# A change to a kernel

A Trainium2 kernel in raw Bass. Each change is traced through the code before it is run; then its result is given, and at the end why.

## The inputs

From the reference program:

~~~python
kernel_name = 'mk_prb_d1_jaxref_r8_c1e1c4'
~~~

The reference program's inputs, by name, type and shape:

~~~text
L0_attn_x: float32 [4, 512, 128]
L0_attn_Wq: float32 [128, 128]
L0_attn_Wk: float32 [128, 128]
L0_attn_Wv: float32 [128, 128]
L0_attn_Wo: float32 [128, 128]
L0_attn_W_down_kv: float32 [128, 32]
L0_attn_W_up_k: float32 [32, 128]
L0_attn_W_up_v: float32 [32, 128]
L0_ffn_Wr: float32 [8, 128]
L0_ffn_br: float32 [8]
L0_ffn_W1: float32 [8, 512, 128]
L0_ffn_b1: float32 [8, 512]
L0_ffn_W2: float32 [8, 128, 512]
L0_ffn_b2: float32 [8, 128]
L0_ffn_ln_w: float32 [128]
L0_ffn_ln_b: float32 [128]
~~~

## The kernel

This version passes the check below.

~~~python
import concourse.bass as bass
from concourse import mybir
from contextlib import ExitStack
fp32 = mybir.dt.float32
bf16 = mybir.dt.bfloat16
i32 = mybir.dt.int32
ALU = mybir.AluOpType
ACT = mybir.ActivationFunctionType
AX = mybir.AxisListType
P = 128
B, S, D = 4, 512, 128
HEADS, HD = 16, 8
LATENT = 32
EXPERTS, F = 8, 512
QT = S // P
TILES = B * QT
PAIRS = B * HEADS
FC = F // P
CLAMP = 10000.0
SCALE = 1.0 / (float(D) ** 0.5 + 1e-8)
SLOTS = 2
SAFE = 64.0
GROUP = 4
GROUPS = PAIRS // GROUP
UNITS = 2 * PAIRS
QUADS = UNITS // GROUP
PARTS = 3
PRODUCTS = [(0, 0), (0, 1), (1, 0), (0, 2), (2, 0), (1, 1)]
VW = HD + 1
def build(nc, x, wq, wk, wv, wo, w_down, w_up_k, w_up_v, w_router, b_router, w1, b1, w2, b2, ln_w, ln_b,
          decay, identity, fold, mend, head_ones, out):
    with ExitStack() as ctx:
        def sb(name, shape, dt=fp32):
            return ctx.enter_context(nc.sbuf_tensor(name, shape, dt))
        def sem(name):
            return ctx.enter_context(nc.semaphore(name))
        x_sb = sb("x_sb", [P, TILES, D])
        xn = x_sb
        xnT = sb("xnT", [D, TILES * P])
        wq_sb, wk_sb, wv_sb, wo_sb = (sb(n, [D, D]) for n in ("wq_sb", "wk_sb", "wv_sb", "wo_sb"))
        wq_cols = sb("wq_cols", [D, D])
        wdown_sb = sb("wdown_sb", [D, LATENT])
        wup_sb = sb("wup_sb", [LATENT, 2, D])
        wkvT_sb = sb("wkvT_sb", [D, D])
        wlatT_sb = sb("wlatT_sb", [LATENT, D])
        wrec_sb = sb("wrec_sb", [D, 2, D])
        wr_sb = sb("wr_sb", [EXPERTS, D])
        wrT_sb = sb("wrT_sb", [D, EXPERTS])
        rows_sb = sb("rows_sb", [1, EXPERTS + 2 * D])
        rows_bc = sb("rows_bc", [P, EXPERTS + 2 * D])
        ones_row = sb("ones_row", [1, P])
        b1_sb = sb("b1_sb", [EXPERTS * FC, P])
        b1T_sb = sb("b1T_sb", [P, EXPERTS * FC])
        b2_sb = sb("b2_sb", [EXPERTS, D])
        w_raw = sb("w_raw", [P, 2, EXPERTS * FC, P])
        w1_sb, w2_sb = w_raw[:, 0], w_raw[:, 1]
        probs_fast = w_raw[:].rearrange("p a b c -> p (a b c)").rearrange("p (q g n) -> p q g n", q=2, g=GROUP)
        w1T = sb("w1T", [D, EXPERTS * FC, P])
        w2T = sb("w2T", [P, EXPERTS * FC, D])
        ident = sb("ident", [P, P])
        stats = sb("stats", [P, TILES, 6])
        mv = sb("mv", [P, TILES, 2])
        std = sb("std", [P, TILES])
        rstd = sb("rstd", [P, TILES])
        newton = sb("newton", [P, 3, TILES])
        logits = sb("logits", [P, TILES, EXPERTS])
        rank = sb("rank", [P, TILES, EXPERTS])
        first = sb("first", [P, TILES, EXPERTS])
        second = sb("second", [P, TILES, EXPERTS])
        pick = sb("pick", [P, TILES, EXPERTS])
        top = sb("top", [P, 8, TILES])
        cw = sb("cw", [P, TILES, EXPERTS])
        qT_sb = sb("qT_sb", [D, TILES * P])
        kT_sb = sb("kT_sb", [D, TILES * P])
        v_sb = sb("v_sb", [P, TILES, HEADS, VW])
        attn = qT_sb[:].rearrange("p (t h d) -> p t h d", t=TILES, h=HEADS)
        fold_sb = sb("fold_sb", [P, 2, S])
        mend_sb = [sb(f"mend_sb{half}", [P, 2, (2 * half + 2) * P]) for half in range(2)]
        ones_f = sb("ones_f", [P, HEADS])
        ones_b = sb("ones_b", [P, HEADS], bf16)
        squares = sb("squares", [P, 2, S], bf16)
        square_sums = sb("square_sums", [P, 2 * B])
        finite = sb("finite", [P, 2 * B])
        all_finite = sb("all_finite", [P, 1])
        norm_max = sb("norm_max", [HEADS, B, 2])
        bound = sb("bound", [HEADS, B])
        bound_max = sb("bound_max", [HEADS, 1])
        verdict = sb("verdict", [1, 4])
        flag = sb("flag", [1, 1], i32)
        folded = sb("folded", [P, S])
        parts = sb("parts", [P, 2, PARTS, S], bf16)
        out_heads = sb("out_heads", [P, S])
        inv_fast = sb("inv_fast", [P, QT, GROUP, 1])
        stacked = sb("stacked", [P, 2, 2, HEADS, S], bf16)
        q_rows, k_rows = stacked[:, 0], stacked[:, 1]
        words = stacked[:].rearrange("p a b h s -> p (a b h s)").bitcast(fp32)
        spot = [0]
        def over(n, size, part=P):
            a = words[0:part, spot[0]:spot[0] + n * size].rearrange("p (n s) -> p n s", n=n)
            spot[0] += n * size
            return a
        decay_sb = over(QT, S)
        q_head, k_head = over(SLOTS, S, HD), over(SLOTS, S, HD)
        clipped, decayed, probs, probsT = (over(SLOTS, S) for _ in range(4))
        spot[0] = 0
        hidden = over(2 * FC, S).rearrange("p (a c) s -> p a c s", a=2)
        cwT = over(TILES, P, EXPERTS)
        x_again = over(TILES, D)
        z = over(TILES, D)
        row_max = sb("row_max", [P, SLOTS])
        neg_max = sb("neg_max", [P, SLOTS])
        row_sum = sb("row_sum", [P, SLOTS])
        inv_sum = sb("inv_sum", [P, SLOTS])
        acc = xn
        attnT = kT_sb[:].rearrange("p (t f) -> p t f", t=TILES)
        ps = ctx.enter_context(nc.psum_tensor("ps", [P, 8, 512], fp32))
        q_scr = nc.dram_tensor("q_scr", (PAIRS, HD, S), fp32, kind="Internal").ap()
        k_scr = nc.dram_tensor("k_scr", (PAIRS, HD, S), fp32, kind="Internal").ap()
        x_in = [sem(f"x_in{b}") for b in range(B)]
        small_in, w1_in, w2_in, decay_in = sem("small_in"), sem("w1_in"), sem("w2_in"), sem("decay_in")
        scratch_out, stored = sem("scratch_out"), sem("stored")
        head_in = [sem(f"head_in{u}") for u in range(SLOTS)]
        dve, gen_step = sem("dve_step"), sem("gen_step")
        ones_set, kv_sum, var_ready, std_ready, xn_ready = (
            sem(n) for n in ("ones_set", "kv_sum", "var_ready", "std_ready", "xn_ready"))
        prep_psum, prep_copied = sem("prep_psum"), sem("prep_copied")
        xnT_psum, xnT_ready = sem("xnT_psum"), sem("xnT_ready")
        wT_psum, wT_ready = sem("wT_psum"), sem("wT_ready")
        proj_psum, qk_ready, v_ready, logits_ready = (
            sem(n) for n in ("proj_psum", "qk_ready", "v_ready", "logits_ready"))
        gap_ready, gap_exp = sem("gap_ready"), sem("gap_exp")
        scores_ready, scores_read, max_ready, probs_ready = (
            sem(n) for n in ("scores_ready", "scores_read", "max_ready", "probs_ready"))
        probsT_psum, probsT_ready, attn_psum, attn_read = (
            sem(n) for n in ("probsT_psum", "probsT_ready", "attn_psum", "attn_read"))
        cw_ready, cwT_psum, cwT_ready, bias_psum, acc_ready = (
            sem(n) for n in ("cw_ready", "cwT_psum", "cwT_ready", "bias_psum", "acc_ready"))
        x_back = sem("x_back")
        const_in, zeroed, v_ones = sem("const_in"), sem("zeroed"), sem("v_ones")
        squares_ready, norms_psum, norms_read, checks_ready, checks_psum, flag_ready = (
            sem(n) for n in ("squares_ready", "norms_psum", "norms_read", "checks_ready", "checks_psum", "flag_ready"))
        parts_ready = sem("parts_ready")
        rows_in = [sem(f"rows_in{u}") for u in range(2)]
        pool_step = sem("pool_step")
        fast_scores, fast_fixed, fast_probs, fast_used, fast_out, fast_heads, fast_outT, fast_done = (
            sem(n) for n in ("fast_scores", "fast_fixed", "fast_probs", "fast_used", "fast_out", "fast_heads",
                             "fast_outT", "fast_done"))
        fast_step, after_step = sem("fast_step"), sem("after_step")
        hidden_psum, hidden_ready, y_psum, y_read = (
            sem(n) for n in ("hidden_psum", "hidden_ready", "y_psum", "y_read"))
        attnT_psum, attnT_ready, wo_psum, z_var, z_std, out_ready = (
            sem(n) for n in ("attnT_psum", "attnT_ready", "wo_psum", "z_var", "z_std", "out_ready"))
        w_groups = 2 * EXPERTS
        def head_rows(ap, b):
            return ap[:, b * S:(b + 1) * S]
        def split(eng, waiter, then, b, sides):
            waiter.wait_ge(const_in, 48)
            for side in sides:
                kept = (qT_sb, kT_sb)[side]
                buf = folded[:]
                waiter.wait_ge(qk_ready, 2 * b + side + 1)
                if b:
                    waiter.wait_ge(rows_in[(b - 1) % 2], len(PRODUCTS) * 2 * 16 * ((b - 1) // 2 + 1))
                then(eng.tensor_tensor(buf, kept[:, b * S:(b + 1) * S], fold_sb[:, side, :], ALU.mult))
                then(eng.tensor_copy(parts[:, side, 0, :], buf), parts_ready)
                then(eng.tensor_tensor(buf, buf, parts[:, side, 0, :], ALU.subtract))
                then(eng.tensor_copy(parts[:, side, 1, :], buf), parts_ready)
                then(eng.tensor_tensor(parts[:, side, 2, :], buf, parts[:, side, 1, :],
                                       ALU.subtract), parts_ready)
        block = ctx.enter_context(nc.Block())
        @block.gpsimd
        def _(pool):
            steps = [0]
            def then(ins, signal=None):
                if signal is None:
                    steps[0] += 1
                    ins.then_inc(pool_step, 1)
                    pool.wait_ge(pool_step, steps[0])
                else:
                    ins.then_inc(signal, 1)
                    done[0] += 1
                    pool.wait_ge(signal, done[0])
            done = [2 * PARTS]
            nc.gpsimd.memset(stacked[:], 0.0).then_inc(zeroed, 1)
            nc.gpsimd.memset(v_sb[:, :, :, HD:VW], 1.0).then_inc(v_ones, 1)
            pool.wait_ge(parts_ready, 2 * PARTS)
            split(nc.gpsimd, pool, then, 1, (0, 1))
            pool.wait_ge(flag_ready, 1)
            fast = pool.value_load(flag[0:1, 0:1], min_val=0, max_val=1)
            with pool.If(fast == 1):
                for b in range(2, B):
                    split(nc.gpsimd, pool, then, b, (0, 1))
        @block.sync
        def _(sp):
            for b in range(B):
                sp.dma_start(x_sb[:, b * QT:(b + 1) * QT, :],
                             x[b].rearrange("(t p) d -> p t d", p=P)).then_inc(x_in[b], 16)
            for dst, src in ((ident[:], identity), (wk_sb[:], wk), (wv_sb[:], wv), (wq_sb[:], wq),
                             (wdown_sb[:], w_down), (wup_sb[:, 0, :], w_up_k), (wup_sb[:, 1, :], w_up_v),
                             (wr_sb[:], w_router), (wo_sb[:], wo),
                             (b1_sb[:], b1.rearrange("e (c p) -> (e c) p", p=P)), (b2_sb[:], b2),
                             (rows_sb[0:1, 0:EXPERTS], b_router.rearrange("(a n) -> a n", a=1)),
                             (rows_sb[0:1, EXPERTS:EXPERTS + D], ln_w.rearrange("(a n) -> a n", a=1)),
                             (rows_sb[0:1, EXPERTS + D:], ln_b.rearrange("(a n) -> a n", a=1)), (ones_f[:], head_ones)):
                sp.dma_start(dst, src).then_inc(small_in, 16)
            sp.dma_start(fold_sb[:], fold).then_inc(const_in, 16)
            for half in range(2):
                sp.dma_start(mend_sb[half][:], mend[2 * half * P:(2 * half + 2) * P, 0:(2 * half + 2) * P]
                             .rearrange("(t p) q -> p t q", p=P)).then_inc(const_in, 16)
            sp.dma_start(w1_sb, w1.rearrange("e (c p) h -> p (e c) h", p=P)).then_inc(w1_in, 16)
            sp.dma_start(w2_sb.rearrange("p (e c) f -> p e (c f)", c=FC),
                         w2.rearrange("e h f -> h e f")).then_inc(w2_in, 16)
            sp.wait_ge(zeroed, 1)
            def stack_rows(b):
                for side in range(2):
                    for part in range(PARTS):
                        sp.wait_ge(parts_ready, (b * 2 + side) * PARTS + part + 1)
                        for n, product in enumerate(PRODUCTS):
                            if product[side] == part:
                                sp.dma_start(stacked[n * HD:(n + 1) * HD, side, b % 2, :, :],
                                             parts[:, side, part, :]).then_inc(rows_in[b % 2], 16)
            stack_rows(0)
            stack_rows(1)
            sp.wait_ge(flag_ready, 1)
            fast = sp.value_load(flag[0:1, 0:1], min_val=0, max_val=1)
            for b in range(2):
                sp.wait_ge(rows_in[b], len(PRODUCTS) * 2 * 16)
            with sp.If(fast == 1):
                for b in range(2, B):
                    sp.wait_ge(fast_scores, (b - 1) * UNITS // B)
                    stack_rows(b)
            with sp.Else():
                sp.dma_start(decay_sb, decay.rearrange("(t p) k -> p t k", p=P)).then_inc(decay_in, 16)
                for sc, src in ((q_scr, qT_sb), (k_scr, kT_sb)):
                    for b in range(B):
                        sp.dma_start(sc[b * HEADS:(b + 1) * HEADS].rearrange("h d s -> d h s"),
                                     head_rows(src, b)).then_inc(scratch_out, 16)
                sp.wait_ge(scratch_out, 2 * B * 16)
                def load_head(pair, u):
                    sp.dma_start(q_head[:, u:u + 1, :], q_scr[bass.ds(pair, 1)].rearrange("a d s -> d a s")).then_inc(head_in[u], 16)
                    sp.dma_start(k_head[:, u:u + 1, :], k_scr[bass.ds(pair, 1)].rearrange("a d s -> d a s")).then_inc(head_in[u], 16)
                for u in range(SLOTS):
                    load_head(u, u)
                with sp.Fori(0, PAIRS // SLOTS - 1) as m:
                    n = m * SLOTS
                    for u in range(SLOTS):
                        sp.wait_ge(scores_ready, (n + (u + 1)) * QT)
                        load_head(n + (SLOTS + u), u)
            sp.wait_ge(cwT_psum, 1)
            for b in range(B):
                sp.dma_start(x_again[:, b * QT:(b + 1) * QT, :], x[b].rearrange("(t p) d -> p t d", p=P)).then_inc(x_back, 16)
            for t in range(TILES):
                sp.wait_ge(out_ready, t + 1)
                sp.dma_start(out[t // QT, (t % QT) * P:(t % QT + 1) * P, :], z[:, t, :]).then_inc(stored, 16)
            sp.wait_ge(stored, TILES * 16)
        @block.tensor
        def _(pe):
            pe.wait_ge(small_in, 15 * 16)
            pe.wait_ge(ones_set, 1)
            nc.tensor.transpose(ps[:, 0, 0:EXPERTS], wr_sb[:], ident[0:EXPERTS, 0:EXPERTS])
            nc.tensor.transpose(ps[:, 0, 8:40], b1_sb[:], ident[0:32, 0:32]).then_inc(prep_psum, 1)
            nc.tensor.matmul(ps[:, 1, 0:EXPERTS + 2 * D], ones_row[:], rows_sb[:], start=True, stop=True).then_inc(prep_psum, 1)
            pe.wait_ge(kv_sum, 1)
            nc.tensor.transpose(ps[:, 2, 0:D], wk_sb[:], ident[:]).then_inc(prep_psum, 1)
            pe.wait_ge(prep_copied, 3)
            nc.tensor.matmul(ps[0:LATENT, 3, 0:D], wdown_sb[:], wkvT_sb[:], start=True, stop=True).then_inc(prep_psum, 1)
            pe.wait_ge(prep_copied, 4)
            nc.tensor.matmul(ps[:, 5, 0:2 * D], wlatT_sb[:], wup_sb[:].rearrange("l a d -> l (a d)"),
                             start=True, stop=True).then_inc(prep_psum, 1)
            pe.wait_ge(prep_copied, 5)
            for b in range(B):
                pe.wait_ge(xn_ready, (b + 1) * QT)
                for t in range(QT):
                    last = nc.tensor.transpose(ps[:, b, t * P:(t + 1) * P], xn[:, b * QT + t, :], ident[:])
                last.then_inc(xnT_psum, 1)
            def norms(b):
                pe.wait_ge(squares_ready, 2 * (b + 1))
                if b:
                    pe.wait_ge(norms_read, b)
                for side in range(2):
                    last = nc.tensor.matmul(ps[0:HEADS, side, :], ones_b[:], squares[:, side, :], start=True, stop=True)
                last.then_inc(norms_psum, 1)
            for b in range(B):
                tok = slice(b * S, (b + 1) * S)
                pe.wait_ge(xnT_ready, b + 1)
                if b:
                    pe.wait_ge(qk_ready, 2 * b)
                    pe.wait_ge(v_ready, b)
                    pe.wait_ge(logits_ready, b)
                nc.tensor.matmul(ps[:, 4, :], wq_cols[:], xnT[:, tok], start=True, stop=True)
                nc.tensor.matmul(ps[:, 5, :], wrec_sb[:, 0, :], xnT[:, tok], start=True, stop=True)
                for t in range(QT):
                    tile = xnT[:, (b * QT + t) * P:(b * QT + t + 1) * P]
                    nc.tensor.matmul(ps[:, 6, t * D:(t + 1) * D], tile, wrec_sb[:, 1, :], start=True, stop=True)
                for t in range(QT):
                    tile = xnT[:, (b * QT + t) * P:(b * QT + t + 1) * P]
                    last = nc.tensor.matmul(ps[:, 7, t * EXPERTS:(t + 1) * EXPERTS], tile, wrT_sb[:], start=True, stop=True)
                last.then_inc(proj_psum, 1)
                if b:
                    norms(b - 1)
            norms(B - 1)
            pe.wait_ge(checks_ready, 1)
            nc.tensor.transpose(ps[0:1, 2, 0:P], all_finite[:], ident[:])
            nc.tensor.transpose(ps[0:1, 2, P:P + HEADS], bound_max[:], ident[0:HEADS, 0:HEADS]).then_inc(checks_psum, 1)
            for g in range(w_groups):
                src, loaded = (w1_sb, w1_in) if g < EXPERTS else (w2_sb, w2_in)
                pe.wait_ge(loaded, 16)
                if g == 0:
                    pe.wait_ge(norms_read, B)
                    pe.wait_ge(flag_ready, 1)
                if g >= 4:
                    pe.wait_ge(wT_ready, g - 3)
                for c in range(FC):
                    last = nc.tensor.transpose(ps[:, g % 4, c * P:(c + 1) * P],
                                               src[:, (g % EXPERTS) * FC + c, :], ident[:])
                last.then_inc(wT_psum, 1)
            pe.wait_ge(wT_ready, w_groups)
            pe.wait_ge(qk_ready, 2 * B)
            pe.wait_ge(v_ready, B)
            fast = pe.value_load(flag[0:1, 0:1], min_val=0, max_val=1)
            with pe.If(fast == 1):
                def scores(n):
                    group, half, g = n // (2 * GROUP), n // GROUP % 2, n % GROUP
                    b, h = divmod(group * GROUP + g, HEADS)
                    if n % (UNITS // B) == 0:
                        pe.wait_ge(rows_in[b % 2], (b // 2 + 1) * len(PRODUCTS) * 2 * 16)
                    if n >= 2:
                        pe.wait_ge(fast_probs, n - 1)
                    for k in range(2):
                        keys = (2 * half + k) * P
                        last = nc.tensor.matmul(ps[:, 2 * (n % 2) + k, :], k_rows[:, b % 2, h, keys:keys + P],
                                                q_rows[:, b % 2, h, :], start=True, stop=True)
                    last.then_inc(fast_scores, 1)
                def outputs(quad, k):
                    group, half = divmod(quad, 2)
                    tile = 2 * half + k
                    if k == 0:
                        pe.wait_ge(fast_probs, (quad + 1) * GROUP)
                    if tile == 0 and group:
                        pe.wait_ge(fast_heads, group)
                    for g in range(GROUP):
                        b, h = divmod(group * GROUP + g, HEADS)
                        last = nc.tensor.matmul(ps[32 * g:32 * g + VW, 4, :], v_sb[:, b * QT + tile, h, :],
                                                probs_fast[:, quad % 2, g, k * S:(k + 1) * S],
                                                start=(tile == 0), stop=(tile == QT - 1))
                    if k == 1:
                        last.then_inc(fast_used, 1)
                def turn(group):
                    pe.wait_ge(fast_heads, group + 1)
                    if group:
                        pe.wait_ge(fast_done, group)
                    for t in range(QT):
                        last = nc.tensor.transpose(ps[:, 5, t * P:(t + 1) * P], out_heads[:, t * P:(t + 1) * P], ident[:])
                    last.then_inc(fast_outT, 1)
                pe.wait_ge(v_ones, 1)
                scores(0)
                scores(1)
                for n in range(2, UNITS + 4):
                    if n < UNITS:
                        scores(n)
                    quad, at = divmod(n - 1 - GROUP, GROUP)
                    if 0 <= quad < QUADS and at < 2:
                        outputs(quad, at)
                    if quad >= 1 and quad % 2 == 0 and at == 2:
                        turn(quad // 2 - 1)
                turn(GROUPS - 1)
                pe.wait_ge(fast_done, GROUPS)
            with pe.Else():
                def scores(pair, u, t):
                    s = t % SLOTS
                    nc.tensor.matmul(ps[:, s, :], q_head[:, u, t * P:(t + 1) * P], k_head[:, u, :],
                                     start=True, stop=True).then_inc(scores_ready, 1)
                def transposes(s):
                    for k in range(QT):
                        last = nc.tensor.transpose(ps[:, 2 + s, k * P:(k + 1) * P], probs[:, s, k * P:(k + 1) * P], ident[:])
                    last.then_inc(probsT_psum, 1)
                def outputs(b, h, s):
                    for k in range(QT):
                        last = nc.tensor.matmul(ps[:, 4 + s, 0:HD], probsT[:, s, k * P:(k + 1) * P],
                                                v_sb[:, bass.ds(b * QT + k, 1), bass.ds(h, 1), 0:HD], start=(k == 0), stop=(k == QT - 1))
                    last.then_inc(attn_psum, 1)
                with pe.Fori(0, B) as b, pe.Fori(0, HEADS // SLOTS) as m:
                    n = b * HEADS + m * SLOTS
                    for u in range(SLOTS):
                        pe.wait_ge(head_in[u], (n * 16 + 32))
                        for t in range(QT):
                            s = t % SLOTS
                            step = (n + u) * QT + t
                            if u or t >= SLOTS:
                                pe.wait_ge(scores_read, step - 1)
                            else:
                                pe.wait_ge(scores_read, (n + u) * QT + (t - t % SLOTS))
                            scores(n + u, u, t)
                            pe.wait_ge(probs_ready, step + 1)
                            transposes(s)
                            pe.wait_ge(probsT_ready, step + 1)
                            outputs(b, m * SLOTS + u, s)
                pe.wait_ge(attn_read, PAIRS * QT)
            pe.wait_ge(cw_ready, 1)
            for g in range(4):
                for t in range(4):
                    last = nc.tensor.transpose(ps[0:EXPERTS, g, t * P:(t + 1) * P], cw[:, g * 4 + t, :], ident[:])
            last.then_inc(cwT_psum, 1)
            pe.wait_ge(cwT_ready, 1)
            for g in range(4):
                for t in range(4):
                    last = nc.tensor.matmul(ps[:, g, t * D:(t + 1) * D], cwT[:, g * 4 + t, :], b2_sb[:], start=True, stop=True)
            last.then_inc(bias_psum, 1)
            pe.wait_ge(acc_ready, 1)
            with pe.Fori(0, B) as b:
                for e in range(EXPERTS):
                    for c in range(FC):
                        pe.wait_ge(hidden_ready, b * (EXPERTS * FC) + max(e - 1, 0) * FC + (c + 1 if e else 0))
                        nc.tensor.matmul(ps[:, c, :], w1T[:, e * FC + c, :], xnT[:, bass.ds(b * S, S)],
                                         start=True, stop=True).then_inc(hidden_psum, 1)
                    pe.wait_ge(hidden_ready, b * (EXPERTS * FC) + (e + 1) * FC)
                    pe.wait_ge(y_read, b * EXPERTS + max(e - 1, 0))
                    for c in range(FC):
                        for t in range(QT):
                            last = nc.tensor.matmul(ps[:, 4 + e % 2, t * D:(t + 1) * D],
                                                    hidden[:, e % 2, c, t * P:(t + 1) * P], w2T[:, e * FC + c, :],
                                                    start=(c == 0 and t == 0), stop=(c == FC - 1 and t == QT - 1),
                                                    skip_group_check=True)
                    last.then_inc(y_psum, 1)
            for b in range(B):
                for t in range(QT):
                    last = nc.tensor.transpose(ps[:, b, t * P:(t + 1) * P],
                                               attn[:, b * QT + t, :, :].rearrange("p h d -> p (h d)"), ident[:])
                last.then_inc(attnT_psum, 1)
            pe.wait_ge(y_read, B * EXPERTS)
            for b in range(B):
                pe.wait_ge(attnT_ready, b + 1)
                for t in range(QT):
                    last = nc.tensor.matmul(ps[:, 4 + b, t * D:(t + 1) * D], attnT[:, b * QT + t, :], wo_sb[:],
                                            start=True, stop=True)
                last.then_inc(wo_psum, 1)
        @block.scalar
        def _(act):
            act.wait_ge(var_ready, 1)
            nc.scalar.activation(std[:], newton[:, 0, :], ACT.Sqrt).then_inc(std_ready, 1)
            for b in range(B):
                act.wait_ge(xnT_psum, b + 1)
                nc.scalar.copy(xnT[:, b * S:(b + 1) * S], ps[:, b, :]).then_inc(xnT_ready, 1)
            for b in range(B):
                tok = slice(b * S, (b + 1) * S)
                act.wait_ge(proj_psum, b + 1)
                if b:
                    act.wait_ge(norms_psum, b)
                for side, (kept, scale) in enumerate(((qT_sb, SCALE), (kT_sb, 1.0))):
                    nc.scalar.activation(squares[:, side, :], ps[:, 4 + side, :], ACT.Square, scale=scale,
                                         accum_out=square_sums[:, 2 * b + side:2 * b + side + 1]).then_inc(squares_ready, 1)
                    nc.scalar.mul(kept[:, tok], ps[:, 4 + side, :], scale).then_inc(qk_ready, 1)
            for g in range(0, w_groups):
                dst = w1T if g < EXPERTS else w2T
                act.wait_ge(wT_psum, g + 1)
                nc.scalar.copy(dst[:, (g % EXPERTS) * FC:(g % EXPERTS + 1) * FC, :],
                               ps[:, g % 4, :].rearrange("p (c f) -> p c f", c=FC)).then_inc(wT_ready, 1)
            act.wait_ge(gap_ready, 1)
            nc.scalar.activation(top[:, 5, :], top[:, 4, :], ACT.Exp).then_inc(gap_exp, 1)
            act.wait_ge(flag_ready, 1)
            fast = act.value_load(flag[0:1, 0:1], min_val=0, max_val=1)
            with act.If(fast == 1):
                for n in range(UNITS):
                    quad, g = divmod(n, GROUP)
                    act.wait_ge(fast_fixed, n + 1)
                    if quad >= 2 and g == 0:
                        act.wait_ge(fast_used, quad - 1)
                    nc.scalar.activation(probs_fast[:, quad % 2, g, :].rearrange("p (k q) -> p k q", k=2),
                                         ps[:, 2 * (n % 2):2 * (n % 2) + 2, :], ACT.Exp).then_inc(fast_probs, 1)
            with act.Else():
                with act.Fori(0, PAIRS) as n:
                    for t in range(QT):
                        s = t % SLOTS
                        step = n * QT + t
                        act.wait_ge(max_ready, step + 1)
                        nc.scalar.activation(probs[:, s, :], decayed[:, s, :], ACT.Exp, bias=neg_max[:, s:s + 1],
                                             accum_out=row_sum[:, s:s + 1]).then_inc(probs_ready, 1)
                        act.wait_ge(probsT_psum, step + 1)
                        nc.scalar.copy(probsT[:, s, :], ps[:, 2 + s, :]).then_inc(probsT_ready, 1)
            with act.Fori(0, B) as b:
                for e in range(EXPERTS):
                    act.wait_ge(y_psum, b * EXPERTS + max(e - 1, 0))
                    for c in range(FC):
                        act.wait_ge(hidden_psum, b * (EXPERTS * FC) + (e * FC + c + 1))
                        nc.scalar.activation(hidden[:, e % 2, c, :], ps[:, c, :], ACT.Gelu,
                                             bias=b1T_sb[:, e * FC + c:e * FC + c + 1]).then_inc(hidden_ready, 1)
            for b in range(B):
                act.wait_ge(attnT_psum, b + 1)
                nc.scalar.copy(attnT[:, b * QT:(b + 1) * QT, :], ps[:, b, :].rearrange("p (t f) -> p t f", t=QT)).then_inc(attnT_ready, 1)
            act.wait_ge(z_var, 1)
            nc.scalar.activation(std[:], newton[:, 0, :], ACT.Sqrt).then_inc(z_std, 1)
        @block.vector
        def _(v):
            steps = [0]
            split_done = [0]
            def then(ins, signal=None):
                if signal is None:
                    steps[0] += 1
                    ins.then_inc(dve, 1)
                    v.wait_ge(dve, steps[0])
                else:
                    ins.then_inc(signal, 1)
                    split_done[0] += 1
                    v.wait_ge(signal, split_done[0])
            def refine_rstd(var, eps, waits, signal, done):
                then(nc.vector.tensor_scalar(newton[:, 0, :], var, eps, None, ALU.add))
                nc.vector.tensor_copy(newton[:, 1, :], newton[:, 0, :]).then_inc(signal, 1)
                v.wait_ge(done, 1)
                then(nc.vector.reciprocal(rstd[:], std[:]))
                then(nc.vector.tensor_tensor(newton[:, 2, :], rstd[:], rstd[:], ALU.mult))
                then(nc.vector.tensor_tensor(newton[:, 2, :], newton[:, 2, :], newton[:, 0, :], ALU.mult))
                then(nc.vector.tensor_scalar(newton[:, 2, :], newton[:, 2, :], -0.5, 1.5, ALU.mult, ALU.add))
                then(nc.vector.tensor_tensor(rstd[:], rstd[:], newton[:, 2, :], ALU.mult))
            nc.vector.memset(ones_row[:], 1.0).then_inc(ones_set, 1)
            then(nc.vector.memset(ps[:, 4, :], 0.0))
            for e in range(EXPERTS):
                last = nc.vector.memset(rank[:, :, e:e + 1], float(EXPERTS - e))
            then(last)
            for b in range(B):
                v.wait_ge(x_in[b], 16)
                for t in range(b * QT, (b + 1) * QT):
                    last = nc.vector.bn_stats(stats[:, t, :], x_sb[:, t, :])
            then(last)
            for t in range(TILES):
                last = nc.vector.bn_aggr(mv[:, t, :], stats[:, t, :])
            then(last)
            refine_rstd(mv[:, :, 1], 1e-5, None, var_ready, std_ready)
            for t in range(TILES):
                nc.vector.tensor_scalar(xn[:, t, :], x_sb[:, t, :], mv[:, t, 0:1], rstd[:, t:t + 1],
                                        ALU.subtract, ALU.mult).then_inc(xn_ready, 1)
            v.wait_ge(small_in, 15 * 16)
            nc.vector.tensor_tensor(wk_sb[:], wk_sb[:], wv_sb[:], ALU.add).then_inc(kv_sum, 1)
            then(nc.vector.tensor_copy(wq_cols[:].rearrange("p (d h) -> p d h", h=HEADS),
                                       wq_sb[:].rearrange("p (h d) -> p d h", d=HD)))
            then(nc.vector.tensor_copy(ones_b[:], ones_f[:]))
            v.wait_ge(prep_psum, 1)
            nc.vector.tensor_copy(wrT_sb[:], ps[:, 0, 0:EXPERTS])
            nc.vector.tensor_copy(b1T_sb[:], ps[:, 0, 8:40]).then_inc(prep_copied, 1)
            v.wait_ge(prep_psum, 2)
            nc.vector.tensor_copy(rows_bc[:], ps[:, 1, 0:EXPERTS + 2 * D]).then_inc(prep_copied, 1)
            v.wait_ge(prep_psum, 3)
            nc.vector.tensor_copy(wkvT_sb[:], ps[:, 2, 0:D]).then_inc(prep_copied, 1)
            v.wait_ge(prep_psum, 4)
            nc.vector.tensor_copy(wlatT_sb[:], ps[0:LATENT, 3, 0:D]).then_inc(prep_copied, 1)
            v.wait_ge(prep_psum, 5)
            then(nc.vector.tensor_copy(wrec_sb[:, 0, :].rearrange("p (d h) -> p d h", h=HEADS),
                                       ps[:, 5, 0:D].rearrange("p (h d) -> p d h", d=HD)))
            nc.vector.tensor_copy(wrec_sb[:, 1, :], ps[:, 5, D:2 * D]).then_inc(prep_copied, 1)
            def norm_maxima(b):
                v.wait_ge(norms_psum, b + 1)
                nc.vector.tensor_reduce(norm_max[:, b, :], ps[0:HEADS, 0:2, :], AX.X, ALU.max).then_inc(norms_read, 1)
            def check_range():
                v.wait_ge(squares_ready, 2 * B)
                then(nc.vector.tensor_scalar(finite[:], square_sums[:], 1e30, None, ALU.is_le))
                v.wait_ge(norms_read, B)
                then(nc.vector.tensor_reduce(all_finite[:], finite[:], AX.X, ALU.min))
                then(nc.vector.tensor_tensor(bound[:], norm_max[:, :, 0], norm_max[:, :, 1], ALU.mult))
                nc.vector.tensor_reduce(bound_max[:], bound[:], AX.X, ALU.max).then_inc(checks_ready, 1)
                v.wait_ge(checks_psum, 1)
                then(nc.vector.tensor_reduce(verdict[:, 0:1], ps[0:1, 2, 0:P], AX.X, ALU.min))
                then(nc.vector.tensor_reduce(verdict[:, 1:2], ps[0:1, 2, P:P + HEADS], AX.X, ALU.max))
                then(nc.vector.tensor_scalar(verdict[:, 2:3], verdict[:, 1:2], SAFE * SAFE, None, ALU.is_le))
                nc.vector.tensor_tensor(flag[:], verdict[:, 2:3], verdict[:, 0:1], ALU.mult).then_inc(flag_ready, 1)
            for b in range(B):
                v.wait_ge(proj_psum, b + 1)
                nc.vector.tensor_copy(v_sb[:, b * QT:(b + 1) * QT, :, 0:HD],
                                      ps[:, 6, :].rearrange("p (k h d) -> p k h d", k=QT, h=HEADS)).then_inc(v_ready, 1)
                nc.vector.tensor_tensor(logits[:, b * QT:(b + 1) * QT, :],
                                        ps[:, 7, 0:QT * EXPERTS].rearrange("p (t e) -> p t e", t=QT),
                                        rows_bc[:, None, 0:EXPERTS].to_broadcast([P, QT, EXPERTS]), ALU.add).then_inc(logits_ready, 1)
                if b:
                    norm_maxima(b - 1)
                if b == 0:
                    split(nc.vector, v, then, 0, (0, 1))
            norm_maxima(B - 1)
            check_range()
            v.wait_ge(logits_ready, B)
            def top_one(values, largest, onehot):
                ranks = top[:, 2, :]
                then(nc.vector.tensor_reduce(largest, values, AX.X, ALU.max))
                then(nc.vector.tensor_tensor(pick[:], values, largest.unsqueeze(2).to_broadcast([P, TILES, EXPERTS]), ALU.is_equal))
                then(nc.vector.tensor_tensor(pick[:], pick[:], rank[:], ALU.mult))
                then(nc.vector.tensor_reduce(ranks, pick[:], AX.X, ALU.max))
                then(nc.vector.tensor_tensor(onehot, rank[:], ranks.unsqueeze(2).to_broadcast([P, TILES, EXPERTS]), ALU.is_equal))
            top_one(logits[:], top[:, 0, :], first[:])
            then(nc.vector.scalar_tensor_tensor(logits[:], first[:], -3.0e38, logits[:], ALU.mult, ALU.add))
            top_one(logits[:], top[:, 1, :], second[:])
            nc.vector.tensor_tensor(top[:, 4, :], top[:, 1, :], top[:, 0, :], ALU.subtract).then_inc(gap_ready, 1)
            v.wait_ge(gap_exp, 1)
            then(nc.vector.tensor_scalar(top[:, 6, :], top[:, 5, :], 1.0, None, ALU.add))
            then(nc.vector.reciprocal(top[:, 6, :], top[:, 6, :]))
            then(nc.vector.tensor_tensor(top[:, 7, :], top[:, 5, :], top[:, 6, :], ALU.mult))
            then(nc.vector.tensor_tensor(first[:], first[:], top[:, 6, :].unsqueeze(2).to_broadcast([P, TILES, EXPERTS]), ALU.mult))
            then(nc.vector.tensor_tensor(second[:], second[:], top[:, 7, :].unsqueeze(2).to_broadcast([P, TILES, EXPERTS]), ALU.mult))
            nc.vector.tensor_tensor(cw[:], first[:], second[:], ALU.add).then_inc(cw_ready, 1)
            v.wait_ge(flag_ready, 1)
            fast = v.value_load(flag[0:1, 0:1], min_val=0, max_val=1)
            with v.If(fast == 1):
                v.wait_ge(const_in, 48)
                def heads(group):
                    v.wait_ge(fast_used, 2 * (group + 1))
                    if group:
                        v.wait_ge(fast_outT, group)
                    nc.vector.tensor_copy(out_heads[:], ps[:, 4, :]).then_inc(fast_heads, 1)
                def normalise(group):
                    b, h = divmod(group * GROUP, HEADS)
                    v.wait_ge(fast_outT, group + 1)
                    if group:
                        v.wait_ge(fast_done, group)
                    turned = ps[:, 5, :].rearrange("p (t g w) -> p t g w", t=QT, g=GROUP)
                    nc.vector.reciprocal(inv_fast[:], turned[:, :, :, HD:VW]).then_inc(fast_step, 1)
                    v.wait_ge(fast_step, group + 1)
                    nc.vector.tensor_tensor(attn[:, b * QT:(b + 1) * QT, h:h + GROUP, :], turned[:, :, :, 0:HD],
                                            inv_fast[:].to_broadcast([P, QT, GROUP, HD]), ALU.mult).then_inc(fast_done, 1)
                for n in range(UNITS + 2 * GROUP):
                    if n < UNITS:
                        half = n // GROUP % 2
                        wide = (2 * half + 2) * P
                        scores = ps[:, 2 * (n % 2):2 * (n % 2) + 2, 0:wide]
                        v.wait_ge(fast_scores, n + 1)
                        nc.vector.tensor_tensor(scores, scores, mend_sb[half][:],
                                                ALU.mult).then_inc(fast_fixed, 1)
                    group, at = divmod(n - 2 * GROUP, 2 * GROUP)
                    if group >= 0 and at == 3:
                        heads(group)
                    if group >= 0 and at == 6:
                        normalise(group)
            with v.Else():
                v.wait_ge(decay_in, 16)
                base = 0
                LOOP = 3
                with v.Fori(0, B) as b, v.Fori(0, HEADS) as h:
                    n = b * HEADS + h
                    for t in range(QT):
                        s = t % SLOTS
                        step = n * QT + t
                        v.wait_ge(scores_ready, step + 1)
                        nc.vector.tensor_scalar(clipped[:, s, :], ps[:, s, :], CLAMP, -CLAMP, ALU.min, ALU.max).then_inc(scores_read, 1)
                        v.wait_ge(scores_read, step + 1)
                        v.wait_ge(probs_ready, n * QT + max(t - 1, 0))
                        nc.vector.tensor_tensor(decayed[:, s, :], clipped[:, s, :], decay_sb[:, t, :], ALU.mult).then_inc(gen_step, 1)
                        v.wait_ge(gen_step, step * LOOP + (base + 1))
                        nc.vector.tensor_reduce(row_max[:, s:s + 1], decayed[:, s, :], AX.X, ALU.max).then_inc(gen_step, 1)
                        v.wait_ge(gen_step, step * LOOP + (base + 2))
                        nc.vector.tensor_scalar(neg_max[:, s:s + 1], row_max[:, s:s + 1], -1.0, None, ALU.mult).then_inc(max_ready, 1)
                        v.wait_ge(probs_ready, step + 1)
                        nc.vector.reciprocal(inv_sum[:, s:s + 1], row_sum[:, s:s + 1]).then_inc(gen_step, 1)
                        v.wait_ge(gen_step, step * LOOP + (base + 3))
                        v.wait_ge(attn_psum, step + 1)
                        nc.vector.tensor_scalar(attn[:, bass.ds(b * QT + t, 1), bass.ds(h, 1), :], ps[:, 4 + s, 0:HD].unsqueeze(1).unsqueeze(1), inv_sum[:, s:s + 1], None,
                                                ALU.mult).then_inc(attn_read, 1)
            v.wait_ge(cwT_psum, 1)
            then(nc.vector.tensor_copy(cwT.rearrange("e t p -> e (t p)"), ps[0:EXPERTS, 0:4, :].rearrange("e g p -> e (g p)")))
            nc.vector.tensor_copy(top[:, 3, :], top[:, 2, :]).then_inc(cwT_ready, 1)
            v.wait_ge(bias_psum, 1)
            nc.vector.tensor_tensor(acc[:], ps[:, 0:4, :].rearrange("p g (t d) -> p (g t) d", t=4), xn[:], ALU.add).then_inc(acc_ready, 1)
            v.wait_ge(acc_ready, 1)
            with v.Fori(0, B) as b:
                for e in range(EXPERTS):
                    v.wait_ge(y_psum, b * EXPERTS + (e + 1))
                    v.wait_ge(y_read, b * EXPERTS + e)
                    for t in range(QT):
                        tile = acc[:, bass.ds(b * QT + t, 1), :]
                        last = nc.vector.scalar_tensor_tensor(
                            tile, ps[:, 4 + e % 2, t * D:(t + 1) * D], cw[:, bass.ds(b * QT + t, 1), e], tile,
                            ALU.mult, ALU.add)
                    last.then_inc(y_read, 1)
            v.wait_ge(y_read, B * EXPERTS)
            for t in range(TILES):
                last = nc.vector.bn_stats(stats[:, t, :], acc[:, t, :])
            then(last)
            for t in range(TILES):
                last = nc.vector.bn_aggr(mv[:, t, :], stats[:, t, :])
            then(last)
            refine_rstd(mv[:, :, 1], 1e-12, None, z_var, z_std)
            for t in range(TILES):
                last = nc.vector.tensor_scalar(z[:, t, :], acc[:, t, :], mv[:, t, 0:1], rstd[:, t:t + 1],
                                               ALU.subtract, ALU.mult)
            then(last)
            wide = lambda a: rows_bc[:, None, EXPERTS + a * D:EXPERTS + (a + 1) * D].to_broadcast([P, TILES, D])
            then(nc.vector.tensor_tensor(z, z, wide(0), ALU.mult))
            then(nc.vector.tensor_tensor(z, z, wide(1), ALU.add))
            v.wait_ge(x_back, B * 16)
            then(nc.vector.tensor_tensor(z, z, x_again, ALU.add))
            v.wait_ge(wo_psum, B)
            for t in range(TILES):
                nc.vector.tensor_tensor(z[:, t, :], ps[:, 4 + t // QT, (t % QT) * D:(t % QT + 1) * D], z[:, t, :],
                                        ALU.add).then_inc(out_ready, 1)
NAMES = ["L0_attn_x", "L0_attn_Wq", "L0_attn_Wk", "L0_attn_Wv", "L0_attn_Wo", "L0_attn_W_down_kv",
         "L0_attn_W_up_k", "L0_attn_W_up_v", "L0_ffn_Wr", "L0_ffn_br", "L0_ffn_W1", "L0_ffn_b1",
         "L0_ffn_W2", "L0_ffn_b2", "L0_ffn_ln_w", "L0_ffn_ln_b"]
def kernel(**inputs):
    import numpy as np
    import concourse.bacc as bacc
    from concourse.bass_utils import run_bass_kernel_spmd
    nc = bacc.Bacc("TRN2", target_bir_lowering=False, num_devices=1)
    arrays = {name: np.ascontiguousarray(inputs[name]) for name in NAMES}
    at = np.arange(S, dtype=np.float32)
    arrays["decay"] = np.exp(np.float32(-0.01 * 0.01) * np.abs(at[:, None] - at[None, :])).astype(np.float32)
    rate = 0.01 * 0.01
    place = np.arange(S, dtype=np.float64)
    arrays["fold"] = np.ascontiguousarray(np.broadcast_to(
        np.stack([np.exp(-rate * place), np.exp(rate * place)]).astype(np.float32), (P, 2, S)))
    arrays["mend"] = np.exp(-2 * rate * np.maximum(place[:, None] - place[None, :], 0)).astype(np.float32)
    arrays["head_ones"] = np.tile(np.eye(HEADS, dtype=np.float32), (HD, 1))
    arrays["identity"] = np.eye(P, dtype=np.float32)
    arrays = {n: arrays[n] for n in NAMES + ["decay", "identity", "fold", "mend", "head_ones"]}
    aps = [nc.dram_tensor(n, a.shape, mybir.dt.from_np(a.dtype), kind="ExternalInput").ap() for n, a in arrays.items()]
    out = nc.dram_tensor("out", (B, S, D), fp32, kind="ExternalOutput").ap()
    build(nc, *aps, out)
    result = run_bass_kernel_spmd(nc, [arrays], core_ids=[0])
    return result.results[0]["out"]
~~~

## The check

Each version is built for the chip and then run in the instruction-level simulator with its race detector on. The run must end, and the outputs must be finite and agree with the reference within bounds. A version can fail by a data race, a semaphore race, a deadlock, NaN or inf, wrong values, a read of memory that it has not written, or a refusal by the build. The simulator fills memory that was never written with NaN and refuses most reads of bytes that still belong to an earlier tile.

## Change 1, to the kernel above

~~~diff
--- before.py
+++ after.py
@@ -19,7 +19,7 @@
 CLAMP = 10000.0
 SCALE = 1.0 / (float(D) ** 0.5 + 1e-8)
 SLOTS = 2
-SAFE = 64.0
+SAFE = 0.5
 GROUP = 4
 GROUPS = PAIRS // GROUP
 UNITS = 2 * PAIRS
@@ -386,10 +386,6 @@
                         for t in range(QT):
                             s = t % SLOTS
                             step = (n + u) * QT + t
-                            if u or t >= SLOTS:
-                                pe.wait_ge(scores_read, step - 1)
-                            else:
-                                pe.wait_ge(scores_read, (n + u) * QT + (t - t % SLOTS))
                             scores(n + u, u, t)
                             pe.wait_ge(probs_ready, step + 1)
                             transposes(s)
@@ -410,11 +406,13 @@
             with pe.Fori(0, B) as b:
                 for e in range(EXPERTS):
                     for c in range(FC):
-                        pe.wait_ge(hidden_ready, b * (EXPERTS * FC) + max(e - 1, 0) * FC + (c + 1 if e else 0))
+                        if e:
+                            pe.wait_ge(hidden_ready, b * (EXPERTS * FC) + ((e - 1) * FC + c + 1))
                         nc.tensor.matmul(ps[:, c, :], w1T[:, e * FC + c, :], xnT[:, bass.ds(b * S, S)],
                                          start=True, stop=True).then_inc(hidden_psum, 1)
                     pe.wait_ge(hidden_ready, b * (EXPERTS * FC) + (e + 1) * FC)
-                    pe.wait_ge(y_read, b * EXPERTS + max(e - 1, 0))
+                    if e:
+                        pe.wait_ge(y_read, b * EXPERTS + e)
                     for c in range(FC):
                         for t in range(QT):
                             last = nc.tensor.matmul(ps[:, 4 + e % 2, t * D:(t + 1) * D],
@@ -479,7 +477,8 @@
                         nc.scalar.copy(probsT[:, s, :], ps[:, 2 + s, :]).then_inc(probsT_ready, 1)
             with act.Fori(0, B) as b:
                 for e in range(EXPERTS):
-                    act.wait_ge(y_psum, b * EXPERTS + max(e - 1, 0))
+                    if e >= 2:
+                        act.wait_ge(y_psum, b * EXPERTS + (e - 1))
                     for c in range(FC):
                         act.wait_ge(hidden_psum, b * (EXPERTS * FC) + (e * FC + c + 1))
                         nc.scalar.activation(hidden[:, e % 2, c, :], ps[:, c, :], ACT.Gelu,
@@ -637,7 +636,6 @@
                         v.wait_ge(scores_ready, step + 1)
                         nc.vector.tensor_scalar(clipped[:, s, :], ps[:, s, :], CLAMP, -CLAMP, ALU.min, ALU.max).then_inc(scores_read, 1)
                         v.wait_ge(scores_read, step + 1)
-                        v.wait_ge(probs_ready, n * QT + max(t - 1, 0))
                         nc.vector.tensor_tensor(decayed[:, s, :], clipped[:, s, :], decay_sb[:, t, :], ALU.mult).then_inc(gen_step, 1)
                         v.wait_ge(gen_step, step * LOOP + (base + 1))
                         nc.vector.tensor_reduce(row_max[:, s:s + 1], decayed[:, s, :], AX.X, ALU.max).then_inc(gen_step, 1)
@@ -658,7 +656,8 @@
             with v.Fori(0, B) as b:
                 for e in range(EXPERTS):
                     v.wait_ge(y_psum, b * EXPERTS + (e + 1))
-                    v.wait_ge(y_read, b * EXPERTS + e)
+                    if e:
+                        v.wait_ge(y_read, b * EXPERTS + e)
                     for t in range(QT):
                         tile = acc[:, bass.ds(b * QT + t, 1), :]
                         last = nc.vector.scalar_tensor_tensor(
~~~

### Trace

1. The diff, hunk by hunk.
 - `SAFE` 64.0 to 0.5: alters the limit in `verdict[:, 2:3]`, hence `flag`, hence the branch taken on five engines.
 - PE general path: both `scores_read` waits before `scores(n + u, u, t)` go; banks 0 and 1.
 - PE expert loop: the `hidden_ready` wait is skipped at e=0 (banks 0-3); `y_read` becomes b*8+e and is skipped at e=0 (banks 4, 5).
 - ACT expert loop: the `y_psum` wait is skipped at e=0 and e=1; buffer `hidden`.
 - DVE general path: the `probs_ready` wait before the write of `decayed` goes.
 - DVE expert loop: the self-wait on `y_read` is skipped at e=0; buffer `acc`.

2. `SAFE`. The test is `verdict[:, 1:2] <= SAFE * SAFE`, now 0.25 instead of 4096, on the largest product of squared head norms of q and k. The input scales are not printed. For projection weights of about 1/sqrt(fan-in), q elements have variance near 1/128 after `SCALE`, so 8 of them give about 0.06 and a maximum near 0.2. k has variance near 2, so its squared norm is 16 or more. The product is then in the units, above 0.25 and below 4096, which turns `flag` from 1 to 0. With much smaller weights the flag stays 1. The general path therefore has to be traced whole, not only at its edits.

3. PE `scores`. Does step 2 overwrite bank 0 while DVE still clips step 0? At step 1 PE has waited `probsT_ready` 2. ACT raises that after its exp of step 1, which waited `max_ready` 2, which DVE raises after `scores_read` 2. Step 0 was read earlier. At step 0 the old wait was for 0. At step 255 PE holds `probsT_ready` 255, so step 253 has been read. The chain closes on every step.

4. DVE `decayed[:, s, :]`. At step 2 the write needs the exp of step 0 to be done. At step 1 DVE passed `v.wait_ge(probs_ready, step + 1)`, that is 2, before `reciprocal`. Likewise step 255 follows `probs_ready` 255. `neg_max` and `clipped` are covered by the same wait.

5. Banks 0-3 at e=0. At b=1, e=0, does a hidden matmul overwrite a bank that Gelu of b=0, e=7 reads? Before the y matmuls of e=7 PE waited `hidden_ready` 0*32+8*4 = 32, which is all of b=0. For b=0 the wait for `acc_ready` precedes the loop. For e >= 1 the value is unchanged: e=1, c=0, b=0 gives 1 both ways. Closed.

6. Banks 4 and 5. At b=1, e=0, bank 4 was last read by DVE at b=0, e=6, giving `y_read` 7. PE at b=0, e=7 waited for exactly 7 under the new formula. At b=1, e=1, bank 5 needs 8 and the wait is for 9. Stricter waits could deadlock: at e=1 PE asks for 1, and DVE raises it from `y_psum` 1, already issued. No cycle.

7. ACT `hidden`. At b=1, e=1, slot 1 was read by the y matmuls of b=0, e=7. ACT waits `hidden_psum` 32+4+1 = 37, raised by a matmul issued after those y matmuls. The Trainium skill's TensorE page states that matmuls start and complete in program order, so the reads are over. The same holds for e=0 with 33. For e=2 the wait stays at b*8+1.

8. DVE `acc` at e=0. Batch b touches tiles 4b..4b+3, disjoint from the preceding batch, and their first contents come from the write behind `v.wait_ge(acc_ready, 1)`. The increments of `y_read` come from one FIFO engine. Closed.

9. The rest of the general path: buffers of `words`. SP waits `rows_in[b]` 192 (6 products, 2 sides, 16) for both, then writes `decay_sb`; DVE waits `decay_in`. So the overlay on `stacked` is ordered. `head_in[u]` asks n*16+32: 32 at n=0, 64 at n=2, 1024 at n=62, matching two DMAs per pair. Reloads follow `scores_ready`. Bank 4+s at step 2 follows DVE's read at step 0 through `max_ready` 3. Those close.

10. SP's copies `sp.dma_start(sc[...], head_rows(src, b))` read all of `qT_sb` and `kT_sb`. What orders them after ACT's `nc.scalar.mul(kept[:, tok], ...)`? SP has no `qk_ready` wait. Its waits are `zeroed`, `parts_ready` up to 12, `flag_ready` and `rows_in`. `parts_ready` reaches back to `qk_ready` 4 only, batches 0 and 1.

11. The flag might cover batches 2 and 3. DVE's `check_range` waits `squares_ready` 8 and `norms_read` 4; PE's `norms(3)` waits `squares_ready` 8. ACT issues for side 1 first the Square that raises `squares_ready` to 8, and only then the `mul` into `kT_sb[:, 1536:2048]` that raises `qk_ready` to 8. Batch 2 and q of batch 3 precede that Square in ACT's FIFO. k of batch 3 follows it.

12. Another route could still exist. PE's last `qk_ready` wait ahead of the flag is 6, at b=3. Its wait `pe.wait_ge(qk_ready, 2 * B)` sits after the weight transposes, which themselves wait for `flag_ready`, and SP does not depend on it before the copies. GpSimd's `split` for b=3 is inside its fast branch. So nothing orders ACT's write of `kT_sb` columns 1536-2047 before the DMA read into `k_scr[48:64]`. The time gap is probably long, so values would likely be right, but no semaphore joins the two accesses. The fast path does not run these copies.

13. Weighing. All removed waits are implied by others or not needed. The changed threshold likely sends the run into the general branch, where the k copy of batch 3 is an unordered write and read of SBUF. The forecast is a data race there; if the inputs are small enough to keep the flag at 1, the version passes, with the `hidden` overwrite of step 7 as the riskiest edit, closed by `hidden_psum`.

Verdict before the run: it fails with a data race (chance of passing: 38 in 100).

### Result

The version failed with a data race.

~~~text
RaceCondition: Single-core race (core 0)
READ(kT_sb) without proper synchronization with prior op WRITE(kT_sb) which is Activation instruction #21, but this READ is only synchronized with Activation instructions through #20. The current op is SDMA packets on HWDGE queue of SP (qSPDynamicHW) engines 0,1,2,3,4,5,6,7 (#56 on engine 0).
Prior Instruction I-1951 : ACT Activation out=[dt.float32@kT_sb_set+1536:[[2048, 128], [1, 512]]] in=[dt.float32@ps_set+2560:[[4096, 128], [1, 512]], 0, 1, 0] func=ActivationFunctionType.Identity  update:S[qk_ready]++1
Current Instruction I-267 :  SP DMACopy out=[dt.float32@k_scr_set+196608:[[512, 8], [4096, 16], [1, 512]]] in=[dt.float32@kT_sb_set+1536:[[2048, 128], [1, 1], [1, 512]]] queue=qSPDynamicHW mode=Copy oob_is_err=True cce_op=AluOpType.bypass single_packet=False ant_dge_precooked=False  update:S[scratch_out]+=16
~~~

## Trying a fix

Steps 10 to 12 found this: `kT_sb_set+1536` is batch 3 of k, `k_scr_set+196608` is 48*4096, and Activation #21 is the last `qk_ready` increment. The new `SAFE` exposes it. SP's copies need all eight counts, so the wait belongs in its general branch.

~~~diff
--- before.py
+++ after.py
@@ -232,4 +232,5 @@
             with sp.Else():
                 sp.dma_start(decay_sb, decay.rearrange("(t p) k -> p t k", p=P)).then_inc(decay_in, 16)
+                sp.wait_ge(qk_ready, 2 * B)
                 for sc, src in ((q_scr, qT_sb), (k_scr, kT_sb)):
                     for b in range(B):
~~~

ACT raises `qk_ready` eight times, each on a `mul` into q or k, so a count of 8 puts every such write before all eight copies. ACT reaches it without anything SP still owes, so no deadlock arises. The risk is a second fault later in the general path, which the stopped run never reached; its chains of `scores_read`, `probs_ready`, `head_in` and the reused `words` close when traced, and the waits removed in the expert loop are implied by other waits or not needed. Chance of passing: 86 in 100.

The patched version passed the check.

The run confirms that the added wait cures the race and that no second fault follows in the general path; no chip ran the patched version. "SP's copies need all eight counts" is too wide: only the k copy of batch 3 needs count 8, the other seven are ordered by `flag_ready`. The wait stands before the loop, so those seven copies are held for it too. No removed wait was tested alone.

## Why change 1 failed

The Trainium skill's overview gives the rule: engines synchronize only through semaphores, so a flag orders what its chain counted and not the ACT write issued next. The kernel before the change prints the same unguarded copies; it likely took the `If` branch, where `parts_ready` follows `qk_ready`. On a chip nothing orders the pair either, but a long PE and DVE chain stands between, so stale data is unlikely.

The trace in hindsight. Steps 11 and 12 decided it and hold: the flag's chain ends one ACT operation short of the last k write, and no other wait reaches SP. Step 2 rested on a guess about unprinted input scales; the result settles which branch ran, since the racing copy stands only in `Else`. The removed waits of steps 3 to 8 gain support from the patched version, which keeps them all out and passes with one added wait, though none was tested alone.

To carry over. When a changed threshold switches the run to a branch that was idle, recheck each buffer that branch reads: a flag derived from one ACT operation does not cover the ACT write issued right after it.
